# A change to a kernel

A Trainium2 kernel in raw Bass. Each change is traced through the code before it is run; then its result is given, and at the end why.

## The inputs

From the reference program:

~~~python
kernel_name = 'mk_perceiver_d1_seqx_r4_85c551'
~~~

The reference program's inputs, by name, type and shape:

~~~text
x: float32 [64, 32, 256]
ctx_1024: float32 [64, 257, 256]
L0_xattn_Wq: float32 [256, 256]
L0_xattn_bq: float32 [256]
L0_xattn_Wk: float32 [256, 256]
L0_xattn_bk: float32 [256]
L0_xattn_Wv: float32 [256, 256]
L0_xattn_bv: float32 [256]
L0_attn_Wq: float32 [256, 256]
L0_attn_bq: float32 [256]
L0_attn_Wk: float32 [256, 256]
L0_attn_bk: float32 [256]
L0_attn_Wv: float32 [256, 256]
L0_attn_bv: float32 [256]
L0_attn_Wo: float32 [256, 256]
L0_attn_bo: float32 [256]
L0_ffn_gate_W: float32 [256, 8]
L0_ffn_W1: float32 [8, 256, 512]
L0_ffn_b1: float32 [8, 512]
L0_ffn_W2: float32 [8, 512, 256]
L0_ffn_b2: float32 [8, 256]
~~~

## The kernel

This version passes the check below. Parts that the changes do not touch are left out, as marked.

~~~python
from contextlib import ExitStack
import numpy as np
import concourse.bass as bass
from concourse import mybir
ALU = mybir.AluOpType
ACT = mybir.ActivationFunctionType
AX = mybir.AxisListType
F32 = mybir.dt.float32
BF16 = mybir.dt.bfloat16
I32 = mybir.dt.int32
U32 = mybir.dt.uint32
P = 128
B, T, D = 64, 32, 256
S = 257
H, DH = 16, 16
E, HID = 8, 512
N = B * T
GB = P // T
G = N // P
DC = D // P
SK = (S - 1) // P
HC = P // DH
HQ = P // T
TOP = 2
TILES = (N * TOP - E) // P + E
LOOK = 8
RING = 4
TABLE = -(-TILES // LOOK) * LOOK
SLOTS = E * N + TABLE * P
ROPE_BASE = 10000.0
LN_EPS = 1e-5
MASKED = -1e30
C_IDENT = 0
C_ROPE = C_IDENT + P
C_HEAD = C_ROPE + T
C_VHEAD = C_HEAD + HC
C_CAUSAL = C_VHEAD + HQ
C_EXPERT = C_CAUSAL + T
C_FIRST = C_EXPERT + E
C_TOKEN = C_FIRST + E
C_TILE = C_TOKEN + 1
C_FULL = C_TILE + TABLE
C_EARLIER = C_FULL + N // P
C_UP_TO = C_EARLIER + P
C_END = C_UP_TO + E * E
# ... lines 46 to 63 left out
def empty_slots():
    slots = np.zeros((SLOTS, 2), np.int32)
    slots[:, 0] = N + np.arange(SLOTS) % P
    return slots
class Group:
    def __init__(self, i, c):
        self.i, self.c, self.p = i, c, c % 2
    def count(self, before=0):
        return self.i * 2 + (self.c + 1 - before)
    def visits(self):
        return self.i + (self.c // 2 + 1)
    def index(self):
        return self.i * 2 + self.c
class Tile:
    def __init__(self, i, c):
        self.i, self.c, self.pair, self.ring, self.slot = i, c, c % 2, c % RING, c % LOOK
    def index(self):
        return self.i * LOOK + self.c
    def count(self, before=0):
        return self.i * LOOK + (self.c + 1 - before)
    def ring_visits(self):
        return self.i * (LOOK // RING) + (self.c // RING + 1)
    def slot_visits(self):
        return self.i + (self.c // LOOK + 1)
    def ahead(self, n):
        return Tile(self.i, self.c + n)
def tiles(engine, step):
    whole = (TILES - RING + 1) // LOOK
    for c in range(LOOK):
        t = Tile(0, c)
        step(t, *(t.ahead(k) for k in range(1, RING)))
    with engine.Fori(1, whole) as i:
        for c in range(LOOK):
            t = Tile(i, c)
            step(t, *(t.ahead(k) for k in range(1, RING)))
    for n in range(whole * LOOK, TILES):
        t = Tile(n // LOOK, n % LOOK)
        step(t, *(t.ahead(k) if n + k < TILES else None for k in range(1, RING)))
def wait(engine, semaphore, value):
    if not (isinstance(value, int) and value <= 0):
        engine.wait_ge(semaphore, value)
def pipeline(engine, slot):
    def groups(i, u, known):
        return [Group(i, u - lag) if not known or 0 <= 2 * i + u - lag < G else None for lag in (0, 1, 2, 3, -1)]
    for t in range(4):
        slot(*groups(t // 2, t % 2, True))
    with engine.Fori(2, G // 2 - 1) as i:
        for u in range(2):
            slot(*groups(i, u, False))
    for t in range(G - 2, G + 3):
        slot(*groups(t // 2, t % 2, True))
def run(*steps):
    for step, group in steps:
        if group is not None:
            step(group)
def wait_apart(engine, semaphore, value, passed):
    wait(engine, semaphore, value)
    if not isinstance(value, int):
        engine.sem_inc(passed, 1)
def perceiver_layer(nc, x, ctx, consts, slots_init, xWq, xbq, xWk, xbk, xWvT, xbv, WqT, bq, WkT, bk, WvT, bv, WoT, bo,
                    gate_W, W1, b1, W2, b2, out):
    SCALE = float(D) ** -0.5
    ATT_SCALE = float(DH) ** -0.5
    with ExitStack() as stack:
        slots = nc.dram_tensor("slots", (SLOTS, 2), I32, kind="Internal").ap()
        normed_rows = nc.dram_tensor("normed_rows", (N + P, D), F32, kind="Internal").ap()
        def sb(name, shape, dt=F32):
            return stack.enter_context(nc.sbuf_tensor(name, shape, dt))
        def ps(name, shape=(P, 512), dt=F32):
            return stack.enter_context(nc.psum_tensor(name, list(shape), dt))
        def sem(name):
            return stack.enter_context(nc.semaphore(name))
# ... lines 136 to 278 left out
        def as_heads(ap, h, w):
            return ap.rearrange("p (h w) -> p h w", h=h, w=w)
# ... lines 281 to 312 left out
            def store(d):
                sp.wait_ge(s["xn3_ready"], d.count())
                sp.dma_start(normed_rows[bass.ds(d.index() * P, P)], xn3[:, d.p]).then_inc(rows_stored[d.p], 16)
                sp.wait_ge(s["x3_ready"], d.count())
                sp.dma_start(out[bass.ds(d.index() * P, P)], x3[:, d.p]).then_inc(out_stored[d.p], 16)
            def slot(a, b, d, c, f):
                run((store, d))
                if a is not None and not (isinstance(a.i, int) and a.index() + 2 >= G):
                    load(Group(a.i, a.c + 2))
                if a is not None and isinstance(a.i, int) and a.index() == 0:
                    for k in range(DC):
                        sp.dma_start(w1[:, :, k], W1[:, k * P:(k + 1) * P].rearrange("e p n -> p e n")).then_inc(w1_in, 16)
                    for src, dst in ((b1, b1_rows), (b2, b2_rows)):
                        sp.dma_start(dst[:].rearrange("p e n -> p (e n)"),
                                     src.rearrange("e n -> (e n)").unsqueeze(0).broadcast_to([P, E * src.shape[1]])).then_inc(b12_in, 16)
                if a is not None and isinstance(a.i, int) and a.index() == 1:
                    for k in range(HID // P):
                        sp.dma_start(w2[:, :, k], W2[:, k * P:(k + 1) * P].rearrange("e p n -> p e n")).then_inc(w2_in, 16)
# ... lines 331 to 333 left out
            def load_ids(t):
                first = sp.value_load(table[0:1, 1, bass.ds(t.index(), 1)], min_val=0, max_val=SLOTS - P)
                sp.dma_start(ids[:, t.slot], slots[bass.ds(first, P)]).then_inc(ids_loaded[t.slot], 16)
# ... lines 337 to 347 left out
        def _(pool):
# ... lines 349 to 355 left out
            nc.gpsimd.tensor_copy(earlier[:], cst[:, C_EARLIER:C_EARLIER + P]).then_inc(tri_ready, 1)
            def rstd_of(g, n):
                pool.wait_ge(s[f"mv{n}"], g.count())
                nc.gpsimd.tensor_tensor(var_eps[:, n - 1], mean_var[:, n - 1, 1:2], eps[:], ALU.add).then_inc(s[f"eps{n}"], 1)
                pool.wait_ge(s[f"eps{n}"], g.count())
                nc.gpsimd.tensor_tensor(rstd[:, n - 1], var_eps[:, n - 1], power[:], ALU.pow).then_inc(s[f"rstd{n}"], 1)
            def residual1(g):
                pool.wait_ge(x_loaded[g.p], g.visits() * 16)
                nc.gpsimd.tensor_tensor(x_bv[:, g.p], x_in[:, g.p], xbv_rows[:], ALU.add).then_inc(s["x_bv_ready"], 1)
            pool.wait_ge(rows_in, 32)
            rstd_of(Group(0, 0), 1)
            residual1(Group(0, 0))
            def key_heads(b):
                pool.wait_ge(s["kT_ready"], b.count())
                nc.gpsimd.tensor_tensor(
                    k_heads[:, 1].rearrange("p b (h k) -> p b h k", h=HC)[:, :, 0:HC // 2],
                    kT[:, 1].rearrange("p (b k) -> p b k", b=GB).unsqueeze(2).broadcast_to([P, GB, HC // 2, T]),
                    head_mask[:, 0:HC // 2].unsqueeze(1).unsqueeze(3).broadcast_to([P, GB, HC // 2, T]), ALU.mult).then_inc(s["k_heads1"], 1)
            def less_largest(b):
                pool.wait_ge(s["att_max_ready"], b.count())
                nc.gpsimd.tensor_tensor(att_sub[:], att[:], att_max[:].unsqueeze(2).broadcast_to([P, H, T]),
                                        ALU.subtract).then_inc(s["att_sub_ready"], 1)
            def residual2(a):
                pool.wait_ge(s["x1_ready"], a.count())
                nc.gpsimd.tensor_tensor(x1_bo[:, a.p], x1[:, a.p], bo_rows[:], ALU.add).then_inc(s["x1_bo_ready"], 1)
            def residual3(d):
                pool.wait_ge(s["xn3_ready"], d.count())
                if not (isinstance(d.i, int) and d.index() < 2):
                    pool.wait_ge(out_stored[d.p], d.visits() * 16 - 16)
                nc.gpsimd.tensor_tensor(x3[:, d.p], x2[:, d.p], xn3[:, d.p], ALU.add).then_inc(s["x3_ready"], 1)
            def scatter(c):
                if isinstance(c.i, int) and c.index() == 0:
                    pool.wait_ge(slots_empty, 16)
                pool.wait_ge(s["row_ready"], c.count())
                wait_apart(pool, s["place_slot_ready"], c.count(), pool_passed)
                for k in range(TOP):
                    nc.gpsimd.indirect_dma_start(
                        out=slots, out_offset=bass.IndirectOffsetOnAxis(ap=place_slot[:, k:k + 1], axis=0),
                        in_=slot_row[:, k], in_offset=None).then_inc(scattered, 16)
            def slot(a, b, d, c, f):
                run((key_heads, b), (lambda g: rstd_of(g, 3), d), (lambda g: rstd_of(g, 1), f), (residual1, f),
                    (residual3, d), (less_largest, b), (lambda g: rstd_of(g, 2), a), (residual2, a), (scatter, c))
            pipeline(pool, slot)
            for sm in rows_stored + out_stored:
                pool.wait_ge(sm, 16 * (G // 2))
            pool.wait_ge(spare_stored, 32)
            def gather(t):
                wait_apart(pool, ids_loaded[t.slot], t.slot_visits() * 16, pool_passed)
                nc.gpsimd.indirect_dma_start(
                    out=xg[:, t.ring], out_offset=None, in_=normed_rows,
                    in_offset=bass.IndirectOffsetOnAxis(ap=ids[:, t.slot, 0:1], axis=0)).then_inc(gathered[t.ring], 16)
            for n in range(RING - 1):
                gather(Tile(0, n))
            def step(t, following, after, ahead):
                if ahead is not None:
                    wait(pool, s["xgT_ps"], t.count(1))
                    gather(ahead)
                pool.wait_ge(s["exp_scaled_ready"], t.count())
                wait_apart(pool, added, t.count(1) * 16, pool_passed)
                nc.gpsimd.indirect_dma_start(
                    out=out, out_offset=bass.IndirectOffsetOnAxis(ap=ids[:, t.slot, 0:1], axis=0),
                    in_=exp_scaled[:, t.pair], in_offset=None, compute_op=ALU.add).then_inc(added, 16)
            tiles(pool, step)
        @block.scalar
        def _(act):
            act.wait_ge(fused, 1)
            nc.scalar.activation(wqk[:], xa[0][:].rearrange("p (c d) -> p c d", c=DC), ACT.Copy, scale=SCALE).then_inc(fused_copied, 1)
            def copy_out(dst, bank, cols, ready, done, g):
                act.wait_ge(s[ready], g.count())
                nc.scalar.copy(dst, bank[:, 0:cols]).then_inc(s[done], 1)
            def with_bias(dst, bank, bias, ready, done, g):
                act.wait_ge(s[ready], g.count())
                for c in range(DC):
                    last = nc.scalar.activation(dst[:, c], bank[:, c * P:(c + 1) * P], ACT.Identity, bias=bias[:, c:c + 1])
                last.then_inc(s[done], 1)
            def turned(g, b):
                act.wait_ge(s["turned"], g.count(1) * 5 + (b + 1))
                nc.scalar.copy(ctxT[:, g.p, b, :, 0:S - 1], turn[b % 2][:].rearrange("p (c k) -> p c k", c=DC)).then_inc(s["ctxT_ready"], 1)
            def turned_last(g):
                act.wait_ge(s["turned"], g.count(1) * 5 + 5)
                nc.scalar.copy(ctxT[:, g.p, :, :, S - 1],
                               turn[0][:, 0:2 * P].rearrange("p (c b t) -> p b c t", c=DC, b=GB)[:, :, :, 0]).then_inc(s["ctxT_ready"], 1)
# ... lines 438 to 440 left out
            def flat(ap):
                return ap[:].rearrange("p c t -> p (c t)")
            def norm1T(a):
                copy_out(flat(xn1T), xa[0], D, "xn1T_ps", "xn1T_ready", a)
            def norm2T(b):
                copy_out(flat(xn2T), sa[0], D, "xn2T_ps", "xn2T_ready", b)
            def norm3T(c):
                copy_out(flat(xn3T), gp, D, "xn3T_ps", "xn3T_ready", c)
            def queries(a):
                if isinstance(a.i, int) and a.index() == 0:
                    act.wait_ge(fused_sum, 3)
                with_bias(qkT, xa[1], bqk, "qkT_ps", "qkT_ready", a)
            def values(b):
                if isinstance(b.i, int) and b.index() == 0:
                    act.wait_ge(sw_in, 16 * 8)
                act.wait_ge(s["v_ps"], b.count())
                for k in range(DC):
                    last = nc.scalar.activation(
                        vT[:, k], sa[1][:, k * P:(k + 1) * P].rearrange("p (b t) -> p b t", b=GB).unsqueeze(2).broadcast_to([P, GB, HQ, T]),
                        ACT.Identity, bias=b_cols[:, 2, k:k + 1])
                last.then_inc(s["vT_ready"], 1)
            def key_heads(b):
                act.wait_ge(s["kT_ready"], b.count())
                for h in range(HC // 2, HC):
                    last = nc.scalar.activation(k_heads[:, 1, :, h * T:(h + 1) * T], kT[:, 1].rearrange("p (b k) -> p b k", b=GB),
                                                ACT.Copy, scale=head_mask[:, h:h + 1])
                last.then_inc(s["k_heads2"], 1)
            def cross_exp(a):
                act.wait_ge(s["ebias_ready"], a.count())
                nc.scalar.activation(probs[:], xa[0][:, 0:S], ACT.Exp, bias=ebias[:],
                                     accum_out=ssum[:, 0:1]).then_inc(s["probs_ready"], 1)
            def cross_probsT(a):
                copy_out(flat(probsT), xa[1], D, "probsT_ps", "probsT_ready", a)
            def cross_mixT(a):
                copy_out(flat(mixT), xa[0], D, "mixT_ps", "mixT_ready", a)
            def gates_exp(c):
                act.wait_ge(s["logit_bias_ready"], c.count())
                nc.scalar.activation(gate_exp[:], gp[:, 3 * P:3 * P + E], ACT.Exp, bias=logit_bias[:],
                                     accum_out=gate_sum[:, 0:1]).then_inc(s["gate_exp_ready"], 1)
            def self_exp(b):
                act.wait_ge(s["att_sub_ready"], b.count())
                nc.scalar.activation(att_exp[:], att_sub[:], ACT.Exp, scale=ATT_SCALE).then_inc(s["att_exp_ready"], 1)
            def self_weightsT(d):
                copy_out(flat(attT), sa[2], 512, "attT_ps", "attT_ready", d)
            def self_yT(d):
                copy_out(flat(yT), sa[2], D, "yT_ps", "yT_ready", d)
            def slot(a, b, d, c, f):
                run((norm1T, a), (self_weightsT, d), (queries, a), (norm3T, c), (norm2T, b), (cross_exp, a), (self_yT, d),
                    (lambda g: turned(g, 0), f), (values, b), (key_heads, b), (cross_probsT, a), (gates_exp, c),
                    (lambda g: turned(g, 1), f), (lambda g: turned(g, 2), f), (cross_mixT, a),
                    (lambda g: turned(g, 3), f), (turned_last, f), (self_exp, b))
            pipeline(act, slot)
            def step(t, following, after, ahead):
                act.wait_ge(s["hidT_ps"], t.count())
                nc.scalar.activation(hidT[:, t.pair], sa[t.pair][:].rearrange("p (c t) -> p c t", c=HID // P), ACT.Relu).then_inc(s["hidT_ready"], 1)
                if after is not None:
                    expert_xT(after)
            def expert_xT(t):
                act.wait_ge(s["xgT_ps"], t.count())
                nc.scalar.copy(xgT[:, t.pair], turn[t.pair][:, 0:D].rearrange("p (c t) -> p c t", c=DC)).then_inc(s["xgT_ready"], 1)
            expert_xT(Tile(0, 0))
            expert_xT(Tile(0, 1))
            tiles(act, step)
        @block.vector
        def _(dve):
            dve.wait_ge(fused, 1)
            for dst, at, n in ((wqbk_rows, 0, D), (bqbk, D, 1), (bqk, D + 2, DC)):
                nc.vector.tensor_scalar(dst[:], xa[1][:, at:at + n], SCALE, None, ALU.mult).then_inc(fused_sum, 1)
            dve.wait_ge(fused_sum, 3)
            dve.wait_ge(consts_in, 16)
            nc.vector.tensor_copy(v_heads[:, :, :, :, DH].rearrange("p b c h -> p (b c) h"),
                                  vhead_mask.unsqueeze(1).broadcast_to([P, GB * H // HQ, HQ]))
            def norm(g, n, src):
                nc.vector.bn_stats(stats[:, n - 1], src).then_inc(s[f"stats{n}"], 1)
            def mean_of(g, n):
                wait_apart(dve, s[f"stats{n}"], g.count(), dve_passed)
                nc.vector.bn_aggr(mean_var[:, n - 1], stats[:, n - 1]).then_inc(s[f"mv{n}"], 1)
            def normed(g, n, src, dst, done):
                dve.wait_ge(s[f"rstd{n}"], g.count())
                nc.vector.tensor_scalar(dst, src, mean_var[:, n - 1, 0:1], rstd[:, n - 1], ALU.subtract, ALU.mult).then_inc(s[done], 1)
            def norm1(g):
                dve.wait_ge(x_loaded[g.p], g.visits() * 16)
                norm(g, 1, x_in[:, g.p])
            def normed1(g):
                normed(g, 1, x_in[:, g.p], xn1[:, g.p], "xn1")
            def bias_score(g):
                dve.wait_ge(s["xn1"], g.count())
                nc.vector.tensor_tensor_reduce(out=junk[:], in0=xn1[:, g.p], in1=wqbk_rows[:], scale=1.0, scalar=0.0,
                                               op0=ALU.mult, op1=ALU.add, accum_out=qbk[:, g.p, 0:1]).then_inc(s["qbk0"], 1)
            def bias_score_end(g):
                dve.wait_ge(s["qbk0"], g.count())
                nc.vector.tensor_tensor(qbk[:, g.p, 1:2], qbk[:, g.p, 0:1], bqbk[:], ALU.add).then_inc(s["qbk_ready"], 1)
# ... lines 533 to 537 left out
            def rotated(g, bank, at, j, dst, done):
                for c in range(DC):
                    last = nc.vector.scalar_tensor_tensor(
                        out=dst[:, c].rearrange("p (b t) -> p b t", b=GB),
                        in0=bank[:, at + c * P:at + (c + 1) * P].rearrange("p (b t) -> p b t", b=GB),
                        scalar=b_cols[:, j, c:c + 1], in1=rope.unsqueeze(1).broadcast_to([P, GB, T]),
                        op0=ALU.add, op1=ALU.mult)
                last.then_inc(s[done], 1)
            def gate_sum_of(c):
                dve.wait_ge(s["gate_exp_ready"], c.count())
                nc.vector.reciprocal(gate_sum[:, 1:2], gate_sum[:, 0:1]).then_inc(s["gate_recip"], 1)
            def gates_of(c):
                dve.wait_ge(s["gate_recip"], c.count())
                nc.vector.tensor_scalar(gates[:], gate_exp[:], gate_sum[:, 1:2], None, ALU.mult).then_inc(s["gates_ready"], 1)
            def largest_gates(c):
                wait_apart(dve, s["gates_ready"], c.count(), dve_passed)
                nc.vector.max(top_gates[:], gates[:]).then_inc(s["top_gates_ready"], 1)
            def largest_experts(c):
                wait_apart(dve, s["top_gates_ready"], c.count(), dve_passed)
                nc.vector.max_index(top_experts[:], top_gates[:], gates[:]).then_inc(s["top_index"], 1)
                nc.vector.tensor_scalar(top_sum[:, 0:1], top_gates[:, 0:1], top_gates[:, 1:2], 1e-8, ALU.add, ALU.add).then_inc(s["top_sum_ready"], 1)
            def weights_sum(c):
                dve.wait_ge(s["top_index"], c.count())
                nc.vector.tensor_copy(top_expert[:], top_experts[:, 0:TOP]).then_inc(s["top_expert_ready"], 1)
                dve.wait_ge(s["top_sum_ready"], c.count())
                nc.vector.reciprocal(top_sum[:, 1:2], top_sum[:, 0:1]).then_inc(s["top_recip"], 1)
            def chosen_rows(c):
                dve.wait_ge(s["top_expert_ready"], c.count())
                for k in range(TOP):
                    nc.vector.tensor_scalar(chosen[:, k], cst[:, C_EXPERT:C_EXPERT + E], top_expert[:, k:k + 1], None,
                                            ALU.is_equal).then_inc(s["chosen_ready"], 1)
            def routed_rows(c):
                dve.wait_ge(s["chosen_ready"], c.count() * TOP)
                nc.vector.tensor_tensor(routed[:], chosen[:, 0], chosen[:, 1], ALU.add).then_inc(s["routed_ready"], 1)
            def slot_rows(c):
                wait(dve, scattered, c.count(1) * (16 * TOP))
                dve.wait_ge(s["top_recip"], c.count())
                nc.vector.tensor_scalar(slot_row[:, :, 1].bitcast(F32), top_gates[:, 0:TOP], top_sum[:, 1:2], None, ALU.mult)
                nc.vector.tensor_copy(slot_row[:, :, 0], token[:, 0:1].broadcast_to([P, TOP])).then_inc(s["row_ready"], 1)
                dve.wait_ge(s["routed_ready"], c.count())
                nc.vector.tensor_tensor(routed_before[:, 1 - c.p], routed_before[:, c.p], routed[:], ALU.add).then_inc(s["routed_sum"], 1)
                dve.wait_ge(s["row_ready"], c.count())
                nc.vector.tensor_scalar(token[:, 0:1], token[:, 0:1], float(P), None, ALU.add).then_inc(s["token_ready"], 1)
            def gate_places(c):
                dve.wait_ge(s["rank_ps"], c.count())
                nc.vector.tensor_tensor(places[:], gp[:, 3 * P + E:3 * P + 2 * E], cst[:, C_FIRST:C_FIRST + E], ALU.add).then_inc(s["places_ready"], 1)
            def own_places(c):
                dve.wait_ge(s["places_ready"], c.count())
                for k in range(TOP):
                    nc.vector.tensor_tensor_reduce(out=junk[:, k * E:(k + 1) * E], in0=chosen[:, k], in1=places[:], scale=1.0, scalar=0.0,
                                                   op0=ALU.mult, op1=ALU.add, accum_out=place[:, k:k + 1]).then_inc(s["place_ready"], 1)
            def own_slots(c):
                dve.wait_ge(s["place_ready"], c.count() * TOP)
                nc.vector.tensor_copy(place_slot[:], place[:]).then_inc(s["place_slot_ready"], 1)
            nc.vector.tensor_copy(token[:, 0:1], cst[:, C_TOKEN:C_TOKEN + 1]).then_inc(s["token_ready"], 1)
            def keys_queries(b):
                if isinstance(b.i, int) and b.index() == 0:
                    dve.wait_ge(sw_in, 16 * 8)
                dve.wait_ge(s["qk_ps"], b.count())
                rotated(b, sa[0], D, 1, kT, "kT_ready")
                rotated(b, sa[0], 0, 0, qT, "qT_ready")
            def key_heads(b):
                dve.wait_ge(s["kT_ready"], b.count())
                nc.vector.tensor_tensor(
                    k_heads[:, 0].rearrange("p b (h k) -> p b h k", h=HC),
                    kT[:, 0].rearrange("p (b k) -> p b k", b=GB).unsqueeze(2).broadcast_to([P, GB, HC, T]),
                    head_mask.unsqueeze(1).unsqueeze(3).broadcast_to([P, GB, HC, T]), ALU.mult).then_inc(s["k_heads0"], 1)
            def logits_rows(c):
                dve.wait_ge(s["logitsT_ps"], c.count())
                nc.vector.tensor_copy(logitsT[:], gp[0:E, 2 * P:3 * P]).then_inc(s["logitsT_ready"], 1)
            def cross_largest(a):
                dve.wait_ge(s["scores"], a.count())
                nc.vector.tensor_reduce(smax[:], xa[0][:, 0:S], AX.X, ALU.max, negate=True).then_inc(s["smax_ready"], 1)
            def cross_bias(a):
                dve.wait_ge(s["smax_ready"], a.count())
                nc.vector.tensor_scalar(ebias[:], smax[:], qbk[:, a.p, 1:2], qbk[:, a.p, 1:2], ALU.subtract, ALU.add).then_inc(s["ebias_ready"], 1)
            def value_heads(b, n):
                dve.wait_ge(s["vrep_ps"], b.count(1) * 2 + (n + 1))
                nc.vector.tensor_tensor(
                    v_heads[:, 2 * n:2 * n + 2, :, :, 0:DH].rearrange("p b c h w -> p (b c) h w"),
                    sa[1][:].rearrange("p (c h w) -> p c h w", h=HQ, w=DH),
                    vhead_mask.unsqueeze(1).unsqueeze(3).broadcast_to([P, 2 * H // HQ, HQ, DH]), ALU.mult).then_inc(s["v_heads_ready"], 1)
            def self_masked(b):
                dve.wait_ge(s["att_ps"], b.count())
                nc.vector.tensor_tensor(att[:], as_heads(sa[0][:], H, T), causal.unsqueeze(1).broadcast_to([P, H, T]),
                                        ALU.add).then_inc(s["att_masked"], 1)
            def self_largest(b):
                dve.wait_ge(s["att_masked"], b.count())
                nc.vector.tensor_reduce(att_max[:], att[:], AX.X, ALU.max).then_inc(s["att_max_ready"], 1)
            def logits_largest(c):
                dve.wait_ge(s["logits_ps"], c.count())
                nc.vector.tensor_reduce(logit_bias[:], gp[:, 3 * P:3 * P + E], AX.X, ALU.max, negate=True).then_inc(s["logit_bias_ready"], 1)
            def cross_sum(a):
                dve.wait_ge(s["probs_ready"], a.count())
                nc.vector.reciprocal(ssum[:, 1:2], ssum[:, 0:1]).then_inc(s["recip1"], 1)
            def cross_mix(a):
                dve.wait_ge(s["mix_ps"], a.count())
                nc.vector.scalar_tensor_tensor(out=mix[:], in0=ctx_last[:, a.p], scalar=probs[:, S - 1:S],
                                               in1=xa[0][:, 0:D], op0=ALU.mult, op1=ALU.add).then_inc(s["mix_ready"], 1)
            def cross_end(a):
                dve.wait_ge(s["recip1"], a.count())
                dve.wait_ge(s["x_bv_ready"], a.count())
                dve.wait_ge(s["xv_ps"], a.count())
                nc.vector.scalar_tensor_tensor(out=x1[:, a.p], in0=xa[1][:, 0:D], scalar=ssum[:, 1:2], in1=x_bv[:, a.p],
                                               op0=ALU.mult, op1=ALU.add).then_inc(s["x1_ready"], 1)
            def norm2(a):
                dve.wait_ge(s["x1_ready"], a.count())
                norm(a, 2, x1[:, a.p])
            def self_sums(d):
                heads = sa[2][:, 0:H * (DH + 1)].rearrange("p (h w) -> p h w", w=DH + 1)
                dve.wait_ge(s["y_ps"], d.count())
                nc.vector.reciprocal(att_scale[:], heads[:, :, DH]).then_inc(s["att_scale_ready"], 1)
            def self_scaled(d):
                heads = sa[2][:, 0:H * (DH + 1)].rearrange("p (h w) -> p h w", w=DH + 1)
                dve.wait_ge(s["att_scale_ready"], d.count())
                nc.vector.tensor_tensor(as_heads(y[:], H, DH), heads[:, :, 0:DH],
                                        att_scale[:].unsqueeze(2).broadcast_to([P, H, DH]), ALU.mult).then_inc(s["y_ready"], 1)
            def self_end(d):
                dve.wait_ge(s["x1_bo_ready"], d.count())
                dve.wait_ge(s["o_ps"], d.count())
                nc.vector.tensor_tensor(x2[:, d.p], sa[2][:, 0:D], x1_bo[:, d.p], ALU.add).then_inc(s["x2_ready"], 1)
            def norm3(d):
                dve.wait_ge(s["x2_ready"], d.count())
                norm(d, 3, x2[:, d.p])
            def normed2(a):
                normed(a, 2, x1[:, a.p], xn2[:], "xn2_ready")
            def normed3(d):
                if not (isinstance(d.i, int) and d.index() < 2):
                    dve.wait_ge(rows_stored[d.p], d.visits() * 16 - 16)
                normed(d, 3, x2[:, d.p], xn3[:, d.p], "xn3_ready")
            def slot(a, b, d, c, f):
                run((self_sums, d), (self_scaled, d), (cross_largest, a), (cross_bias, a), (logits_rows, c), (norm1, f), (lambda g: mean_of(g, 1), f), (keys_queries, b), (key_heads, b), (logits_largest, c),
                    (self_end, d), (norm3, d), (lambda g: mean_of(g, 3), d), (lambda g: value_heads(g, 0), b), (cross_sum, a), (cross_mix, a), (normed3, d),
                    (lambda g: value_heads(g, 1), b), (normed1, f), (bias_score, f), (bias_score_end, f), (self_masked, b), (self_largest, b), (gate_sum_of, c), (gates_of, c), (largest_gates, c), (largest_experts, c), (weights_sum, c), (chosen_rows, c), (routed_rows, c), (slot_rows, c),
                    (cross_end, a), (norm2, a), (lambda g: mean_of(g, 2), a), (gate_places, c), (own_places, c), (own_slots, c), (normed2, a))
            pipeline(dve, slot)
            dve.wait_ge(s["counts_ps"], 1)
            nc.vector.tensor_copy(counts[:], gp[0:1, 0:E]).then_inc(s["counts_ready"], 1)
            dve.wait_ge(s["counts_ready"], 1)
            nc.vector.tensor_tensor(started[:], counts[:].unsqueeze(2).broadcast_to([1, E, N // P]),
                                    cst[0:1, C_FULL:C_FULL + N // P].unsqueeze(1).broadcast_to([1, E, N // P]),
                                    ALU.is_gt).then_inc(s["started_ready"], 1)
            dve.wait_ge(s["started_ready"], 1)
            nc.vector.tensor_reduce(tile_count[:], started[:], AX.X, ALU.add).then_inc(s["tile_count_ready"], 1)
            dve.wait_ge(s["tile_count_ready"], 1)
            nc.vector.tensor_tensor(up_to[:], tile_count[:].unsqueeze(1).broadcast_to([1, E, E]),
                                    cst[0:1, C_UP_TO:C_UP_TO + E * E].rearrange("p (a b) -> p a b", a=E), ALU.mult).then_inc(s["up_to_ready"], 1)
            dve.wait_ge(s["up_to_ready"], 1)
            nc.vector.tensor_reduce(tile_end[:], up_to[:], AX.X, ALU.add).then_inc(s["tile_end_ready"], 1)
            nc.vector.tensor_scalar(row_skip[:], tile_count[:], -float(P), float(N), ALU.mult, ALU.add).then_inc(s["row_skip_ready"], 1)
            dve.wait_ge(s["tile_end_ready"], 1)
            tile_number = cst[0:1, C_TILE:C_TILE + TABLE]
            nc.vector.tensor_tensor(passed[:], tile_number.unsqueeze(2).broadcast_to([1, TABLE, E]),
                                    tile_end[:].unsqueeze(1).broadcast_to([1, TABLE, E]), ALU.is_ge).then_inc(s["passed_ready"], 1)
            dve.wait_ge(s["passed_ready"], 1)
            dve.wait_ge(s["row_skip_ready"], 1)
            nc.vector.tensor_tensor(passed_rows[:], passed[:], row_skip[:].unsqueeze(1).broadcast_to([1, TABLE, E]),
                                    ALU.mult).then_inc(s["passed_rows_ready"], 1)
            nc.vector.tensor_reduce(tile_expert[:, 0], passed[:], AX.X, ALU.add).then_inc(s["tile_sums"], 1)
# ... lines 697 to 703 left out
            dve.wait_ge(b12_in, 32)
            def expert_of(t):
                return dve.value_load(table[0:1, 0, bass.ds(t.index(), 1)], min_val=0, max_val=E - 1)
            def hidden(t):
                e = expert_of(t)
                dve.wait_ge(s["hid_ps"], t.count())
                nc.vector.tensor_tensor(hid[:, t.pair].unsqueeze(1), xa[t.pair][:].unsqueeze(1), b1_rows[:, bass.ds(e, 1)], ALU.add).then_inc(s["hid_ready"], 1)
            def step(t, following, after, ahead):
                if following is not None:
                    hidden(following)
                e = expert_of(t)
                dve.wait_ge(s["exp_ps"], t.count())
                nc.vector.tensor_tensor(exp_out[:, t.pair].unsqueeze(1), exp_bank[t.pair][:, 0:D].unsqueeze(1), b2_rows[:, bass.ds(e, 1)], ALU.add).then_inc(s["exp_out_ready"], 1)
                dve.wait_ge(s["exp_out_ready"], t.count())
                wait(dve, added, t.count(2) * 16)
                nc.vector.tensor_scalar(exp_scaled[:, t.pair], exp_out[:, t.pair], ids[:, t.slot, 1:2].bitcast(F32), None, ALU.mult).then_inc(s["exp_scaled_ready"], 1)
            hidden(Tile(0, 0))
            tiles(dve, step)
        @block.tensor
        def _(pe):
            mm = nc.tensor.matmul
            def transposes(bank, src, n=DC):
                for c in range(n):
                    last = nc.tensor.transpose(bank[:, c * P:(c + 1) * P], src[:, c * P:(c + 1) * P], ident)
                return last
# ... lines 729 to 743 left out
            pe.wait_ge(consts_in, 16)
            def turn_context(g, b):
                if b == 0:
                    pe.wait_ge(ctx_loaded[g.p], g.visits() * 32)
                wait(pe, s["ctxT_ready"], g.count(1) * 5 + (0, 0, 1, 2)[b])
                for c in range(DC):
                    for k in range(SK):
                        last = nc.tensor.transpose(turn[b % 2][:, (c * SK + k) * P:(c * SK + k + 1) * P],
                                                   ctx_in[:, g.p, b, k, c * P:(c + 1) * P], ident)
                last.then_inc(s["turned"], 1)
            def turn_last(g):
                pe.wait_ge(s["ctxT_ready"], g.count(1) * 5 + 3)
                transposes(turn[0], ctx_last[:, g.p]).then_inc(s["turned"], 1)
            for b in range(GB):
                turn_context(Group(0, 0), b)
# ... lines 759 to 761 left out
            def project(bank, at, w, src):
                for m in range(DC):
                    for k in range(DC):
                        last = mm(bank[:, at + m * P:at + (m + 1) * P], w[:, k, m * P:(m + 1) * P], src[:, k],
                                  start=(k == 0), stop=(k == DC - 1))
                return last
            def norm1T(a):
                pe.wait_ge(s["xn1"], a.count())
                transposes(xa[0], xn1[:, a.p]).then_inc(s["xn1T_ps"], 1)
            def norm2T(b):
                pe.wait_ge(s["xn2_ready"], b.count())
                transposes(sa[0], xn2[:]).then_inc(s["xn2T_ps"], 1)
            def norm3T(c):
                wait(pe, s["places_ready"], c.count(1))
                pe.wait_ge(s["xn3_ready"], c.count())
                transposes(gp, xn3[:, c.p]).then_inc(s["xn3T_ps"], 1)
            def queries(a):
                wait(pe, s["x1_ready"], a.count(1))
                pe.wait_ge(s["xn1T_ready"], a.count())
                project(xa[1], 0, wqk, xn1T).then_inc(s["qkT_ps"], 1)
            def projections(b):
                if isinstance(b.i, int) and b.index() == 0:
                    pe.wait_ge(sw_in, 16 * 8)
                pe.wait_ge(s["xn2T_ready"], b.count())
                project(sa[0], D, w_k, xn2T)
                project(sa[0], 0, w_q, xn2T).then_inc(s["qk_ps"], 1)
                wait(pe, s["v_heads_ready"], b.count(1) * 2)
                project(sa[1], 0, w_v, xn2T).then_inc(s["v_ps"], 1)
            def logits_rows(c):
                if isinstance(c.i, int) and c.index() == 0:
                    pe.wait_ge(gate_in, 16)
                    pe.wait_ge(tri_ready, 1)
                pe.wait_ge(s["xn3T_ready"], c.count())
                for k in range(DC):
                    last = mm(gp[0:E, 2 * P:3 * P], gate_w[:, k], xn3T[:, k], start=(k == 0), stop=(k == DC - 1))
                last.then_inc(s["logitsT_ps"], 1)
            def logits(c):
                wait_apart(pe, s["logitsT_ready"], c.count(), pe_passed)
                nc.tensor.transpose(gp[:, 3 * P:3 * P + E], logitsT[:], ident[0:E, 0:E]).then_inc(s["logits_ps"], 1)
            def ranks(c):
                wait(pe, s["routed_sum"], c.count(1))
                pe.wait_ge(s["routed_ready"], c.count())
                rank = gp[:, 3 * P + E:3 * P + 2 * E]
                mm(rank, earlier[:], routed[:], start=True, stop=False)
                mm(rank, ones[:], routed_before[:, c.p], start=False, stop=True).then_inc(s["rank_ps"], 1)
            def cross_scores(a):
                pe.wait_ge(s["qkT_ready"], a.count())
                pe.wait_ge(s["ctxT_ready"], a.count() * 5)
                for k in range(DC):
                    for j in range(GB):
                        last = mm(xa[0][T * j:T * j + T, 0:S], qkT[:, k, T * j:T * j + T], ctxT[:, a.p, j, k],
                                  start=(k == 0), stop=(k == DC - 1), tile_position=(0, T * j))
                last.then_inc(s["scores"], 1)
            def cross_probsT(a):
                pe.wait_ge(s["probs_ready"], a.count())
                transposes(xa[1], probs[:], SK).then_inc(s["probsT_ps"], 1)
            def cross_mix(a):
                pe.wait_ge(s["probsT_ready"], a.count())
                for k in range(SK):
                    for j in range(GB):
                        last = mm(xa[0][T * j:T * j + T, 0:D], probsT[:, k, T * j:T * j + T], ctx_in[:, a.p, j, k],
                                  start=(k == 0), stop=(k == SK - 1), tile_position=(0, T * j))
                last.then_inc(s["mix_ps"], 1)
            def cross_mixT(a):
                pe.wait_ge(s["mix_ready"], a.count())
                transposes(xa[0], mix[:]).then_inc(s["mixT_ps"], 1)
            def cross_out(a):
                if isinstance(a.i, int) and a.index() == 0:
                    pe.wait_ge(sw_in, 16 * 8)
                pe.wait_ge(s["mixT_ready"], a.count())
                for k in range(DC):
                    last = mm(xa[1][:, 0:D], mixT[:, k], w_xv[:, k], start=(k == 0), stop=(k == DC - 1))
                last.then_inc(s["xv_ps"], 1)
            def spread_values(b, n):
                if n == 0:
                    pe.wait_ge(s["vT_ready"], b.count())
                else:
                    pe.wait_ge(s["v_heads_ready"], b.count(1) * 2 + 1)
                for j in range(2):
                    for k in range(DC):
                        last = nc.tensor.transpose(sa[1][:, j * D + k * P:j * D + (k + 1) * P],
                                                   vT[:, k, 2 * n + j].rearrange("p r t -> p (r t)"), ident)
                last.then_inc(s["vrep_ps"], 1)
# ... lines 845 to 852 left out
                                  k_heads[:, k, j], start=True, stop=True, tile_position=(0, T * j))
                last.then_inc(s["att_ps"], 1)
            def self_weightsT(d):
                wait(pe, s["x2_ready"], d.count(1))
                pe.wait_ge(s["att_exp_ready"], d.count())
                transposes(sa[2], att_exp[:].rearrange("p h k -> p (h k)"), H // HQ).then_inc(s["attT_ps"], 1)
            def self_mix(d):
                pe.wait_ge(s["v_heads_ready"], d.count() * 2)
                pe.wait_ge(s["attT_ready"], d.count())
                w = HQ * (DH + 1)
                for c4 in range(H // HQ):
                    for j in range(GB):
                        last = mm(sa[2][T * j:T * j + T, c4 * w:(c4 + 1) * w], attT[:, c4, T * j:T * j + T],
                                  v_heads[:, j, c4].rearrange("p h w -> p (h w)"), start=True, stop=True, tile_position=(0, T * j))
                last.then_inc(s["y_ps"], 1)
            def self_yT(d):
                pe.wait_ge(s["y_ready"], d.count())
                transposes(sa[2], y[:]).then_inc(s["yT_ps"], 1)
            def self_out(d):
                pe.wait_ge(s["yT_ready"], d.count())
                for k in range(DC):
                    last = mm(sa[2][:, 0:D], yT[:, k], w_o[:, k], start=(k == 0), stop=(k == DC - 1))
                last.then_inc(s["o_ps"], 1)
            def slot(a, b, d, c, f):
                run((norm1T, a), (self_weightsT, d), (queries, a), (norm3T, c), (self_mix, d), (norm2T, b), (cross_scores, a),
                    (logits_rows, c), (self_yT, d), (lambda g: turn_context(g, 0), f), (projections, b), (self_out, d),
                    (logits, c), (cross_probsT, a), (lambda g: turn_context(g, 1), f), (lambda g: spread_values(g, 0), b),
                    (cross_mix, a), (lambda g: turn_context(g, 2), f), (lambda g: spread_values(g, 1), b), (cross_mixT, a),
                    (self_scores, b), (lambda g: turn_context(g, 3), f), (turn_last, f), (cross_out, a), (ranks, c))
            pipeline(pe, slot)
            pe.wait_ge(s["routed_sum"], G)
            pe.wait_ge(s["places_ready"], G)
            mm(gp[0:1, 0:E], ones[:, 0:1], routed_before[:, G % 2], start=True, stop=True).then_inc(s["counts_ps"], 1)
            for sm, n in ((w1_in, DC), (w2_in, HID // P)):
                pe.wait_ge(sm, n * 16)
            pe.wait_ge(s["table_ready"], 1)
            def expert_of(t):
                return pe.value_load(table[0:1, 0, bass.ds(t.index(), 1)], min_val=0, max_val=E - 1)
            def turn_rows(t):
                pe.wait_ge(gathered[t.ring], t.ring_visits() * 16)
                transposes(turn[t.pair], xg[:, t.ring]).then_inc(s["xgT_ps"], 1)
            def up(t):
                e = expert_of(t)
                pe.wait_ge(s["xgT_ready"], t.count())
                for k in range(DC):
                    last = mm(xa[t.pair][:].unsqueeze(1), xgT[:, t.pair, k], w1[:, bass.ds(e, 1), k], start=(k == 0), stop=(k == DC - 1))
                last.then_inc(s["hid_ps"], 1)
            def step(t, following, after, ahead):
                pe.wait_ge(s["hid_ready"], t.count())
                transposes(sa[t.pair], hid[:, t.pair], HID // P).then_inc(s["hidT_ps"], 1)
                if following is not None:
                    up(following)
                e = expert_of(t)
                pe.wait_ge(s["hidT_ready"], t.count())
                for k in range(HID // P):
                    last = mm(exp_bank[t.pair][:, 0:D].unsqueeze(1), hidT[:, t.pair, k], w2[:, bass.ds(e, 1), k], start=(k == 0), stop=(k == HID // P - 1))
                last.then_inc(s["exp_ps"], 1)
                if after is not None:
                    turn_rows(after)
            turn_rows(Tile(0, 0))
            turn_rows(Tile(0, 1))
            up(Tile(0, 0))
            tiles(pe, step)
def kernel(x, ctx_1024, L0_xattn_Wq, L0_xattn_bq, L0_xattn_Wk, L0_xattn_bk, L0_xattn_Wv, L0_xattn_bv,
           L0_attn_Wq, L0_attn_bq, L0_attn_Wk, L0_attn_bk, L0_attn_Wv, L0_attn_bv, L0_attn_Wo, L0_attn_bo,
           L0_ffn_gate_W, L0_ffn_W1, L0_ffn_b1, L0_ffn_W2, L0_ffn_b2):
    from concourse import bacc
    from concourse.bass_utils import run_bass_kernel_spmd
    arrays = {
        "x": np.asarray(x).reshape(N, D), "ctx": ctx_1024,
        "consts": shape_constants(), "slots_init": empty_slots(),
        "xWq": L0_xattn_Wq, "xbq": L0_xattn_bq, "xWk": L0_xattn_Wk, "xbk": L0_xattn_bk,
        "xWvT": np.asarray(L0_xattn_Wv).T, "xbv": L0_xattn_bv,
        "WqT": np.asarray(L0_attn_Wq).T, "bq": L0_attn_bq, "WkT": np.asarray(L0_attn_Wk).T, "bk": L0_attn_bk,
        "WvT": np.asarray(L0_attn_Wv).T, "bv": L0_attn_bv, "WoT": np.asarray(L0_attn_Wo).T, "bo": L0_attn_bo,
        "gate_W": L0_ffn_gate_W, "W1": L0_ffn_W1, "b1": L0_ffn_b1, "W2": L0_ffn_W2, "b2": L0_ffn_b2,
    }
    nc = bacc.Bacc("TRN2", target_bir_lowering=False, num_devices=1)
    in_map, args = {}, []
    for name, a in arrays.items():
        a = np.ascontiguousarray(a)
        in_map[f"in_{name}"] = a
        args.append(nc.dram_tensor(f"in_{name}", a.shape, mybir.dt.from_np(a.dtype), kind="ExternalInput").ap())
    out = nc.dram_tensor("out", (N + P, D), F32, kind="ExternalOutput").ap()
    perceiver_layer(nc, *args, out)
    r = run_bass_kernel_spmd(nc, [in_map], core_ids=[0])
    return r.results[0]["out"][:N].reshape(B, T, D)
~~~

## The check

Each version is built for the chip and then run in the instruction-level simulator with its race detector on. The run must end, and the outputs must be finite and agree with the reference within bounds. A version can fail by a data race, a semaphore race, a deadlock, NaN or inf, wrong values, a read of memory that it has not written, or a refusal by the build. The simulator fills memory that was never written with NaN and refuses most reads of bytes that still belong to an earlier tile.

## Change 1, to the kernel above

~~~diff
--- before.py
+++ after.py
@@ -393,8 +393,12 @@
                         out=slots, out_offset=bass.IndirectOffsetOnAxis(ap=place_slot[:, k:k + 1], axis=0),
                         in_=slot_row[:, k], in_offset=None).then_inc(scattered, 16)
             def slot(a, b, d, c, f):
-                run((key_heads, b), (lambda g: rstd_of(g, 3), d), (lambda g: rstd_of(g, 1), f), (residual1, f),
-                    (residual3, d), (less_largest, b), (lambda g: rstd_of(g, 2), a), (residual2, a), (scatter, c))
+                if d is None:
+                    run((key_heads, b), (lambda g: rstd_of(g, 1), f), (residual1, f), (less_largest, b), (lambda g: rstd_of(g, 2), a), (residual2, a))
+                elif a is None:
+                    run((key_heads, b), (lambda g: rstd_of(g, 3), d), (residual3, d), (less_largest, b), (scatter, c))
+                else:
+                    run((key_heads, b), (lambda g: rstd_of(g, 3), d), (lambda g: rstd_of(g, 1), f), (residual1, f), (residual3, d), (less_largest, b), (lambda g: rstd_of(g, 2), a), (residual2, a), (scatter, c))
             pipeline(pool, slot)
             for sm in rows_stored + out_stored:
                 pool.wait_ge(sm, 16 * (G // 2))
@@ -485,10 +489,12 @@
             def self_yT(d):
                 copy_out(flat(yT), sa[2], D, "yT_ps", "yT_ready", d)
             def slot(a, b, d, c, f):
-                run((norm1T, a), (self_weightsT, d), (queries, a), (norm3T, c), (norm2T, b), (cross_exp, a), (self_yT, d),
-                    (lambda g: turned(g, 0), f), (values, b), (key_heads, b), (cross_probsT, a), (gates_exp, c),
-                    (lambda g: turned(g, 1), f), (lambda g: turned(g, 2), f), (cross_mixT, a),
-                    (lambda g: turned(g, 3), f), (turned_last, f), (self_exp, b))
+                if d is None:
+                    run((norm1T, a), (queries, a), (norm2T, b), (cross_exp, a), (lambda g: turned(g, 0), f), (values, b), (key_heads, b), (cross_probsT, a), (lambda g: turned(g, 1), f), (lambda g: turned(g, 2), f), (cross_mixT, a), (lambda g: turned(g, 3), f), (turned_last, f), (self_exp, b))
+                elif a is None:
+                    run((self_weightsT, d), (norm3T, c), (norm2T, b), (self_yT, d), (values, b), (key_heads, b), (gates_exp, c), (self_exp, b))
+                else:
+                    run((norm1T, a), (self_weightsT, d), (queries, a), (norm3T, c), (norm2T, b), (cross_exp, a), (self_yT, d), (lambda g: turned(g, 0), f), (values, b), (key_heads, b), (cross_probsT, a), (gates_exp, c), (lambda g: turned(g, 1), f), (lambda g: turned(g, 2), f), (cross_mixT, a), (lambda g: turned(g, 3), f), (turned_last, f), (self_exp, b))
             pipeline(act, slot)
             def step(t, following, after, ahead):
                 act.wait_ge(s["hidT_ps"], t.count())
@@ -666,10 +672,12 @@
                     dve.wait_ge(rows_stored[d.p], d.visits() * 16 - 16)
                 normed(d, 3, x2[:, d.p], xn3[:, d.p], "xn3_ready")
             def slot(a, b, d, c, f):
-                run((self_sums, d), (self_scaled, d), (cross_largest, a), (cross_bias, a), (logits_rows, c), (norm1, f), (lambda g: mean_of(g, 1), f), (keys_queries, b), (key_heads, b), (logits_largest, c),
-                    (self_end, d), (norm3, d), (lambda g: mean_of(g, 3), d), (lambda g: value_heads(g, 0), b), (cross_sum, a), (cross_mix, a), (normed3, d),
-                    (lambda g: value_heads(g, 1), b), (normed1, f), (bias_score, f), (bias_score_end, f), (self_masked, b), (self_largest, b), (gate_sum_of, c), (gates_of, c), (largest_gates, c), (largest_experts, c), (weights_sum, c), (chosen_rows, c), (routed_rows, c), (slot_rows, c),
-                    (cross_end, a), (norm2, a), (lambda g: mean_of(g, 2), a), (gate_places, c), (own_places, c), (own_slots, c), (normed2, a))
+                if d is None:
+                    run((cross_largest, a), (cross_bias, a), (norm1, f), (lambda g: mean_of(g, 1), f), (keys_queries, b), (key_heads, b), (lambda g: value_heads(g, 0), b), (cross_sum, a), (cross_mix, a), (lambda g: value_heads(g, 1), b), (normed1, f), (bias_score, f), (bias_score_end, f), (self_masked, b), (self_largest, b), (cross_end, a), (norm2, a), (lambda g: mean_of(g, 2), a), (normed2, a))
+                elif a is None:
+                    run((self_sums, d), (self_scaled, d), (logits_rows, c), (keys_queries, b), (key_heads, b), (logits_largest, c), (self_end, d), (norm3, d), (lambda g: value_heads(g, 0), b), (lambda g: mean_of(g, 3), d), (gate_sum_of, c), (gates_of, c), (largest_gates, c), (normed3, d), (largest_experts, c), (lambda g: value_heads(g, 1), b), (weights_sum, c), (chosen_rows, c), (routed_rows, c), (slot_rows, c), (self_masked, b), (self_largest, b), (gate_places, c), (own_places, c), (own_slots, c))
+                else:
+                    run((self_sums, d), (self_scaled, d), (cross_largest, a), (cross_bias, a), (logits_rows, c), (norm1, f), (lambda g: mean_of(g, 1), f), (keys_queries, b), (key_heads, b), (logits_largest, c), (self_end, d), (norm3, d), (lambda g: value_heads(g, 0), b), (lambda g: mean_of(g, 3), d), (cross_sum, a), (gate_sum_of, c), (gates_of, c), (cross_mix, a), (largest_gates, c), (normed3, d), (largest_experts, c), (lambda g: value_heads(g, 1), b), (weights_sum, c), (normed1, f), (chosen_rows, c), (bias_score, f), (routed_rows, c), (bias_score_end, f), (slot_rows, c), (self_masked, b), (self_largest, b), (gate_places, c), (cross_end, a), (own_places, c), (norm2, a), (own_slots, c), (lambda g: mean_of(g, 2), a), (normed2, a))
             pipeline(dve, slot)
             dve.wait_ge(s["counts_ps"], 1)
             nc.vector.tensor_copy(counts[:], gp[0:1, 0:E]).then_inc(s["counts_ready"], 1)
@@ -874,11 +882,12 @@
                     last = mm(sa[2][:, 0:D], yT[:, k], w_o[:, k], start=(k == 0), stop=(k == DC - 1))
                 last.then_inc(s["o_ps"], 1)
             def slot(a, b, d, c, f):
-                run((norm1T, a), (self_weightsT, d), (queries, a), (norm3T, c), (self_mix, d), (norm2T, b), (cross_scores, a),
-                    (logits_rows, c), (self_yT, d), (lambda g: turn_context(g, 0), f), (projections, b), (self_out, d),
-                    (logits, c), (cross_probsT, a), (lambda g: turn_context(g, 1), f), (lambda g: spread_values(g, 0), b),
-                    (cross_mix, a), (lambda g: turn_context(g, 2), f), (lambda g: spread_values(g, 1), b), (cross_mixT, a),
-                    (self_scores, b), (lambda g: turn_context(g, 3), f), (turn_last, f), (cross_out, a), (ranks, c))
+                if d is None:
+                    run((norm1T, a), (queries, a), (norm2T, b), (cross_scores, a), (lambda g: turn_context(g, 0), f), (projections, b), (cross_probsT, a), (lambda g: turn_context(g, 1), f), (lambda g: spread_values(g, 0), b), (cross_mix, a), (lambda g: turn_context(g, 2), f), (lambda g: spread_values(g, 1), b), (cross_mixT, a), (self_scores, b), (lambda g: turn_context(g, 3), f), (turn_last, f), (cross_out, a))
+                elif a is None:
+                    run((self_weightsT, d), (norm3T, c), (self_mix, d), (norm2T, b), (logits_rows, c), (self_yT, d), (projections, b), (self_out, d), (logits, c), (lambda g: spread_values(g, 0), b), (lambda g: spread_values(g, 1), b), (self_scores, b), (ranks, c))
+                else:
+                    run((norm1T, a), (self_weightsT, d), (queries, a), (norm3T, c), (self_mix, d), (norm2T, b), (cross_scores, a), (logits_rows, c), (self_yT, d), (lambda g: turn_context(g, 0), f), (projections, b), (self_out, d), (logits, c), (cross_probsT, a), (lambda g: turn_context(g, 1), f), (lambda g: spread_values(g, 0), b), (cross_mix, a), (lambda g: turn_context(g, 2), f), (lambda g: spread_values(g, 1), b), (cross_mixT, a), (self_scores, b), (lambda g: turn_context(g, 3), f), (ranks, c), (turn_last, f), (cross_out, a))
             pipeline(pe, slot)
             pe.wait_ge(s["routed_sum"], G)
             pe.wait_ge(s["places_ready"], G)
@@ -891,17 +900,18 @@
             def turn_rows(t):
                 pe.wait_ge(gathered[t.ring], t.ring_visits() * 16)
                 transposes(turn[t.pair], xg[:, t.ring]).then_inc(s["xgT_ps"], 1)
-            def up(t):
-                e = expert_of(t)
+            def up(t, e):
                 pe.wait_ge(s["xgT_ready"], t.count())
                 for k in range(DC):
                     last = mm(xa[t.pair][:].unsqueeze(1), xgT[:, t.pair, k], w1[:, bass.ds(e, 1), k], start=(k == 0), stop=(k == DC - 1))
                 last.then_inc(s["hid_ps"], 1)
             def step(t, following, after, ahead):
+                if following is not None:
+                    following_e = expert_of(following)
                 pe.wait_ge(s["hid_ready"], t.count())
                 transposes(sa[t.pair], hid[:, t.pair], HID // P).then_inc(s["hidT_ps"], 1)
                 if following is not None:
-                    up(following)
+                    up(following, following_e)
                 e = expert_of(t)
                 pe.wait_ge(s["hidT_ready"], t.count())
                 for k in range(HID // P):
@@ -910,8 +920,8 @@
                 if after is not None:
                     turn_rows(after)
             turn_rows(Tile(0, 0))
+            up(Tile(0, 0), expert_of(Tile(0, 0)))
             turn_rows(Tile(0, 1))
-            up(Tile(0, 0))
             tiles(pe, step)
 def kernel(x, ctx_1024, L0_xattn_Wq, L0_xattn_bq, L0_xattn_Wk, L0_xattn_bk, L0_xattn_Wv, L0_xattn_bv,
            L0_attn_Wq, L0_attn_bq, L0_attn_Wk, L0_attn_bk, L0_attn_Wv, L0_attn_bv, L0_attn_Wo, L0_attn_bo,
~~~

### Trace

1. The hunks in order.
 - Pool `slot`: split into three branches on `d is None`, `a is None` and else. Touches scatter, rstd, the residuals and `scattered`.
 - Scalar `slot`: the same split. Touches norm3T, gates_exp, the weight copies and the turned copies.
 - Vector `slot`: the same split, and the gate chain is interleaved with the value-head, cross-mix and norm steps. Touches `gp` reads, `junk`, `slot_row`, `routed`, `routed_before` and `places`.
 - PE `slot`: the same split, and `ranks` moves ahead of `turn_last` and `cross_out`. Touches bank `gp` and `routed_sum`.
 - PE experts: `up(t, e)` takes the expert as an argument, `expert_of(following)` loads before `hid_ready`, and `up(Tile 0)` moves before `turn_rows(Tile 1)`. Touches xa[0] and turn[1].

2. Which groups are None in which slot? `groups` gives lags (0, 1, 2, 3, -1) to the parameters `(a, b, d, c, f)`, and known slots keep a group only if `0 <= 2 * i + u - lag < G`, with G = 2048/128 = 16.
 - t=0: a=0, f=1, b, d and c None.
 - t=1: a=1, b=0, f=2, d and c None.
 - t=2: a=2, b=1, d=0, c None, f=3.
 - t=3: all five present, c=0.
 - Fori i=2..6: t=4..13, `known` False, all five present, so the else branch is built.
 - t=14: all five present. t=15: a=15, d=13, c=12, f None.
 - t=16: a None, b=15, d=14, c=13.
 - t=17: a and b None, d=15, c=14.
 - t=18 (`range(G - 2, G + 3)` ends at 18): a, b and f None; d would be 16, so None; c = 15.

3. Head branch at t=0 and 1: is anything lost under `d is None`? c is None there, so only a, b and f matter. The PE list has norm1T, queries, norm2T, cross_scores, the four turn_context calls, projections, probsT, both spread_values, mix, mixT, self_scores, turn_last and cross_out. That is every a, b and f step. The Vector, Scalar and Pool lists are complete too. t=2 takes the else branch, where `run` drops the None c. The head loses nothing.

4. Tail branch at t=16 and 17: `a is None` with d present. f is None in both, and the lists carry b, d and c steps. Pool has key_heads, rstd 3, residual3, less_largest and scatter. Nothing is missing.

5. t=18: d is None and c = 15. The first test, `if d is None:`, is true, so the third and second branches are never reached. The Vector list there is cross_largest, cross_bias, norm1 and so on through normed2: a, b and f steps only. With those None, `run` emits nothing. The PE list likewise has no norm3T, logits_rows, logits or ranks; Scalar has no norm3T or gates_exp; Pool has no scatter. Hence every routing step of group 15 disappears from all four engines. Before the change, the single list ran the c steps at this slot.

6. What does that do to counters? `routed_sum` is incremented only in `slot_rows(c)`, by 1. Slots t=3..17 run c=0..14, giving 15. `places_ready` comes only from `gate_places(c)`, also 15. After the pipeline the PE has:
 `pe.wait_ge(s["routed_sum"], G)`
 `pe.wait_ge(s["places_ready"], G)`
 Both want 16. The first is never met, so the matmul that carries `.then_inc(s["counts_ps"], 1)` is never issued. Vector then stands at `dve.wait_ge(s["counts_ps"], 1)` for ever. The expert table computed after it is not built. Lines of the table and of the sync engine are partly left out, but the PE wait by itself never ends: `s["routed_sum"]` has no other printed increment, and the omitted Vector lines after `tile_sums` lie beyond the blocked wait.

7. Does the slot order of the else branch fail before that? First, a cycle through `ranks(c)` ahead of `cross_out(a)`. ranks waits `routed_ready` (c), which Vector issues after cross_mix(a), value_heads(1, b) and normed1(f). These need `mix_ps`, the second `vrep_ps` and `rstd1`. PE issues cross_mix and spread_values(1) before ranks; Pool issues rstd 1 for f after rstd 3 for d, whose `mv3` Vector issues earlier. `gate_places` before `cross_end` needs `rank_ps`, for which PE needs self_scores (lines partly left out) and turn_context 3, itself waiting on `ctxT_ready` of turned 0 and 1. None of these printed waits hangs on cross_end. No cycle.

8. Does moving `gate_sum_of` before `cross_mix(a)` block? It waits `gate_exp_ready`; Scalar runs gates_exp after cross_probsT(a), which needs `probsT_ps`, and PE's cross_probsT waits only `probs_ready`, set by cross_exp(a), which follows cross_bias on Vector. cross_mix on Vector is not among these. Closed.

9. Bank `gp`. Could PE write rank columns while another engine reads the bank? The readers are norm3T copy, logitsT copy, logits_largest, gates_exp; all precede `gate_exp_ready`, and `routed_ready` (c) follows `gate_sum_of`, `gates_of`, largest_gates in chained waits. The next writer, norm3T(c+1), waits `places_ready` of c. Ordered.

10. `junk` is written by `bias_score` and by `own_places`. Between them stand `wait_ge(s["qbk0"])` in one direction and `wait_ge(s["place_ready"], ...)` in own_slots in the other. `routed` is overwritten by routed_rows(c+1) only after gate_places(c) waited `rank_ps`. `slot_rows` keeps `wait(dve, scattered, c.count(1) * 32)`; Pool's scatter(c-1) needs only `place_slot_ready` and `row_ready` of c-1, from the previous slot. All closed.

11. The expert hunk: `up(Tile 0)` waits `xgT_ready` 1, which needs only turn_rows(0) and Scalar's `expert_xT(Tile(0, 0))`. The table load follows `wait_ge(s["table_ready"], 1)`. It would be sound, but it stands behind the wait of step 6 and is not reached.

12. Ranking. The interleaved order shows no printed race. The lost group 15 at t=18 is certain on every schedule, and it stops PE at 15 of 16 before any output of the experts. Missing routing for 128 rows would also give wrong values, but the run does not reach them. The forecast is a hang at `pe.wait_ge(s["routed_sum"], G)`.

Verdict before the run: it deadlocks (chance of passing: 2 in 100).

### Result

The version deadlocked.

~~~text
DeadlockException: Deadlock detected!
simulate(): machine quiescent with 24 timeline(s) still parked — deadlock:
  core 0 I-1480: parked on SemWait { wait: SyncWait { sync_type: semaphore, id: 241, ant_name: Some("xgT_ps"), wait_mode: sem_ge_imm, wait_value: Some(1), wait_reg: None }, receive_overhead_ns: 8 }
  core 0 I-206: parked on SemWait { wait: SyncWait { sync_type: semaphore, id: 124, ant_name: Some("scattered"), wait_mode: sem_ge_imm, wait_value: Some(512), wait_reg: None }, receive_overhead_ns: 0 }
  core 0 I-2385: parked on SemWait { wait: SyncWait { sync_type: semaphore, id: 229, ant_name: Some("counts_ps"), wait_mode: sem_ge_imm, wait_value: Some(1), wait_reg: None }, receive_overhead_ns: 7 }
[cut]
~~~

## Trying a fix

Step 5 found this fault and step 6 one of the waits, `counts_ps` wanting 1, which is Vector's; `scattered` wanting 512 = 16 * 32 exceeds the 480 of fifteen scatters, and `xgT_ps` wanting 1 lies downstream. The message is cut. All four head tests must also require `c is None`.

~~~diff
--- before.py
+++ after.py
@@ -394,5 +394,5 @@
                         in_=slot_row[:, k], in_offset=None).then_inc(scattered, 16)
             def slot(a, b, d, c, f):
-                if d is None:
+                if c is None and d is None:
                     run((key_heads, b), (lambda g: rstd_of(g, 1), f), (residual1, f), (less_largest, b), (lambda g: rstd_of(g, 2), a), (residual2, a))
                 elif a is None:
@@ -490,5 +490,5 @@
                 copy_out(flat(yT), sa[2], D, "yT_ps", "yT_ready", d)
             def slot(a, b, d, c, f):
-                if d is None:
+                if c is None and d is None:
                     run((norm1T, a), (queries, a), (norm2T, b), (cross_exp, a), (lambda g: turned(g, 0), f), (values, b), (key_heads, b), (cross_probsT, a), (lambda g: turned(g, 1), f), (lambda g: turned(g, 2), f), (cross_mixT, a), (lambda g: turned(g, 3), f), (turned_last, f), (self_exp, b))
                 elif a is None:
@@ -673,5 +673,5 @@
                 normed(d, 3, x2[:, d.p], xn3[:, d.p], "xn3_ready")
             def slot(a, b, d, c, f):
-                if d is None:
+                if c is None and d is None:
                     run((cross_largest, a), (cross_bias, a), (norm1, f), (lambda g: mean_of(g, 1), f), (keys_queries, b), (key_heads, b), (lambda g: value_heads(g, 0), b), (cross_sum, a), (cross_mix, a), (lambda g: value_heads(g, 1), b), (normed1, f), (bias_score, f), (bias_score_end, f), (self_masked, b), (self_largest, b), (cross_end, a), (norm2, a), (lambda g: mean_of(g, 2), a), (normed2, a))
                 elif a is None:
@@ -883,5 +883,5 @@
                 last.then_inc(s["o_ps"], 1)
             def slot(a, b, d, c, f):
-                if d is None:
+                if c is None and d is None:
                     run((norm1T, a), (queries, a), (norm2T, b), (cross_scores, a), (lambda g: turn_context(g, 0), f), (projections, b), (cross_probsT, a), (lambda g: turn_context(g, 1), f), (lambda g: spread_values(g, 0), b), (cross_mix, a), (lambda g: turn_context(g, 2), f), (lambda g: spread_values(g, 1), b), (cross_mixT, a), (self_scores, b), (lambda g: turn_context(g, 3), f), (turn_last, f), (cross_out, a))
                 elif a is None:
~~~

Slots 0 and 1 keep the head lists. At slot 18 `c` is group 15, so the tail branch is taken and `run` drops its None groups; all four engines then route group 15, `routed_sum` and `places_ready` reach 16 and `scattered` reaches 512. The remaining risk is the expert section, which the hang hid: `up(Tile(0, 0), ...)` ahead of the second `turn_rows`, and the earlier table load. Its printed waits appear closed, so a pass is expected. Chance of passing: 91 in 100.

The patched version passed the check.

The run confirms that the patch cures the fault: with group 15's routing steps back, the check passes; the patched version was not run on a chip. It adds no order and gives up no part of the change. The try's "All four head tests must also require `c is None`" is too strong: testing `a is None` first in each `slot` would select the same lists. No hunk was tested alone.

## Why change 1 failed

The deciding rule comes from the code: a wait for 16 cannot be met by 15 increments. Before the change each engine had a single slot list, and `run` dropped only the groups that were None, so a slot with `c` alone still ran every `c` step. A branch chosen by `d` alone can discard a group that is present.

A chip would hang as well; the Trainium skill's page on debugging hangs lists unsatisfiable semaphore waits as a cause. No chip run was made.

The trace in hindsight. The forecast was right, by the real cause. Step 5 decided it, with the slot table of step 2, and step 6 carried it to the PE wait. The trace did not count `scattered`, which falls short for the same lost group, so of the three waits that the message shows step 6 found only `counts_ps`. The wait for 512 on `scattered` is in left-out lines: the printed wait in `slot_rows` asks for at most 480. The PE's own wait on `routed_sum` is not in the part of the message that is shown; it follows from the code, and `counts_ps` standing unmet agrees with it.

Step 10 is false in "needs only `place_slot_ready` and `row_ready`": for group 0, `scatter` also runs `pool.wait_ge(slots_empty, 16)`. Step 9's list of the readers of `gp` leaves out `gate_places`, which reads the rank columns after `gate_exp_ready`; its wait on `rank_ps` and the wait of PE's `norm3T` on `places_ready` keep it ordered, so the conclusion stands.

Step 6 rested partly on left-out Vector lines, and step 7 on the partly left-out `self_scores`. The patched version keeps the same interleaving and the early `up(Tile(0, 0), ...)`, so its pass in the simulator supports steps 7 to 11. The trace named no second fault.

To carry over. When one slot list of a software pipeline is split into branches on which groups are None, tabulate the None pattern of every head and tail slot, the last one above all, and check that the branch it takes holds every step of each group still present. Then compare each increment total with the final wait for all groups.
